# A change to a kernel

A Trainium2 kernel in raw Bass for eight cores. Each change is traced through the code before it is run; then its result is given, and at the end why.

## The inputs

From the reference program:

~~~python
kernel_name = 'mk_vit_tower_d1_tok_img768_r4_cf57db'
~~~

The reference program's inputs, by name, type and shape, before any split over the cores:

~~~text
x: float32 [32, 96, 96, 3]
L0_tok_W: float32 [768, 192]
L0_tok_b: float32 [192]
L0_tok_emb_table: float32 [38, 192]
L0_attn_w_qkv: float32 [576, 192]
L0_attn_w_proj: float32 [192, 192]
L0_attn_b_proj: float32 [192]
L0_ffn_ln1_g: float32 [192]
L0_ffn_ln1_b: float32 [192]
L0_ffn_in_proj_w: float32 [576, 192]
L0_ffn_in_proj_b: float32 [576]
L0_ffn_out_proj_w: float32 [192, 192]
L0_ffn_out_proj_b: float32 [192]
L0_ffn_ln2_g: float32 [192]
L0_ffn_ln2_b: float32 [192]
L0_ffn_router_w: float32 [8, 192]
L0_ffn_router_b: float32 [8]
L0_ffn_w1: float32 [8, 192, 768]
L0_ffn_b1: float32 [8, 768]
L0_ffn_w2: float32 [8, 768, 192]
L0_ffn_b2: float32 [8, 192]
~~~

## The kernel

This version passes the check below. Parts that the changes do not touch are left out, as marked.

~~~python
from contextlib import ExitStack
import numpy as np
import concourse.bass as bass
from concourse import mybir
F32 = mybir.dt.float32
ALU = mybir.AluOpType
ACT = mybir.ActivationFunctionType
AX = mybir.AxisListType
CORES, IMAGES, GRID, PATCH, D = 8, 32, 6, 16, 192
OWN = IMAGES // CORES
OTHERS = IMAGES - OWN
NPATCH = GRID * GRID
TOK = NPATCH + 1
S = TOK + 1
PADS = 64 - TOK
PD = PATCH * PATCH * 3
PC = PD // 128
PIECES = 3
KB = D // 2
OT = 2
PER = OWN // OT
OR = PER * S
XT = 8
XR = OTHERS * NPATCH // XT
TILES = OT + XT
TILE_ROWS = [OR] * OT + [XR] * XT
OWN_COLS = OWN * S
TR = PER * TOK
MC = OWN * TOK
COLS = OWN_COLS + OTHERS * NPATCH
H, DH = 12, 16
HU = 3
NU = H // HU
NG = NU // 2
R = HU * S
UW = 64
UNITS = IMAGES * NU
ITERS = 6
NP = H // 2
HG = H // 4
HP = 128
ALPHA = float(min(np.roots([1.0, 7.0, 15.0, 13.0]).real))
BETA = 7.0 + ALPHA
SHIFT = 13.0 / ALPHA / BETA
STEP = 0.25 * ALPHA * BETA
GROUPS = 4
E, DFF = 8, 768
FC = DFF // 128
EU = E * FC
RING = 12
H_BANKS = 6
FIRST_BLOCK = 8
BLOCKS = [range(0, FIRST_BLOCK)] + [range(j, min(j + H_BANKS, EU)) for j in range(FIRST_BLOCK, EU, H_BANKS)]
KC = D // 64
OUT_ROWS = [slice(0, 32), slice(32, TOK)]
def hidden_bank(j):
    return j % 4 if j < FIRST_BLOCK else (j - FIRST_BLOCK) % H_BANKS
SPREAD = 3
WARM_UP = 7
PE_LEAD = 125
FILL = {(0, 3): 3, (1, 3): 2, (0, 9): 7, (1, 9): 2, (0, 10): 2, (1, 12): 3}
GELU_FILL = 6
LATE = [(0, 11), (1, 11), (1, 12)]
EPS = 1e-5
SCALE = DH ** -0.5
ROOT = float(np.float32(np.sqrt(PADS)))
BIG = 3.0e38
CHUNK_TILES = 2
CHUNK_IMAGES = CHUNK_TILES * XR // NPATCH
CHUNKS = [(0, OWN, 0, OT)] + [(OWN + i * CHUNK_IMAGES, CHUNK_IMAGES, OT + i * CHUNK_TILES, CHUNK_TILES)
                              for i in range(XT // CHUNK_TILES)]
HALVES = 2
KEY_IMAGES = OWN + 2 * CHUNK_IMAGES
def key_image(img):
    return img if img < OWN else OWN + (img - OWN) % (2 * CHUNK_IMAGES)
HALF_ROWS = [slice(0, 64), slice(64, 128)]
BATCHES = [(0, OWN, g, 0) for g in range(NG)]
# ... lines 78 to 81 left out
def last_batch(chunk):
    return max(b for b, batch in enumerate(BATCHES) if batch[3] == chunk)
BATCH_UNITS = [n * HALVES for _, n, _, _ in BATCHES]
UNIT0 = [sum(BATCH_UNITS[:b]) for b in range(len(BATCHES))]
OWN_UNITS = OWN * NU
PAIRS = len(BATCHES) // NG
SUM_ROWS = 64 + HU * PAIRS
SUM_COLS = max(BATCH_UNITS) * S
C_ID = 0
C_SHIFT = C_ID + 128
C_W = C_SHIFT + S
C_HEAD = C_W + 1
C_ONE = C_HEAD + HU
C_HALF = C_ONE + 128
C_STACK = C_HALF + 1
C_SEL = C_STACK + 64
C_COLS = C_SEL + 64 + HU * (PAIRS - 1)
def build(nc, pat_own, pat_oth, w_tok, pos, b_tok, consts, wqk1, wv1, wproj1, bproj1, wqk2, bq2, bk2, wv2, bv2,
          wproj2, bproj2, affine, affine2, router, b_router, w1, w2, b1, b2, pick, out):
    with ExitStack() as ctx:
        embedding = ExitStack()
        scoring = ExitStack()
        def sb(name, shape, stack=ctx):
            return stack.enter_context(nc.sbuf_tensor(f"{name}_sb", shape, F32))
        def sem(name):
            return ctx.enter_context(nc.semaphore(name))
        def sems(name, n):
            return [sem(f"{name}{i}") for i in range(n)]
# ... lines 110 to 116 left out
        X = [sb(f"x_{s}", [128, NP, S]) for s in range(OWN)]
        V = [sb(f"v_{s}", [128, NP, S]) for s in range(OWN)]
        W = [sb(f"w_{s}", [128, NP, S]) for s in range(OWN)]
# ... lines 120 to 213 left out
        ps = ctx.enter_context(nc.psum_tensor("ps", [128, 8, 512], F32))
        bank = [ps[:, i, :] for i in range(8)]
# ... lines 216 to 221 left out
        def at2_bank(t, s):
            return chain_bank[t][(0, 3)[s % PER]]
# ... lines 224 to 258 left out
        cmb_done, cmbt_ps, cmbt_sb, cb_ps, cb_sb0, cb_sb1 = (sem("cmb_done"), sem("cmbt_ps"), sem("cmbt_sb"), sem("cb_ps"),
                                                             sem("cb_sb0"), sem("cb_sb1"))
        h_ps, gelu_done, hc_done, down_done, yt_sb, yo_ps, outs_done = (
            sem("h_ps"), sem("gelu_done"), sem("hc_done"), sem("down_done"), sems("yt_sb", OT), sem("yo_ps"),
            sem("outs_done"))
        hacc_done = sem("hacc_done")
        cmbt_zero, warm_done, v2_end, yt_zero = sem("cmbt_zero"), sem("warm_done"), sem("v2_end"), sem("yt_zero")
        block = ctx.enter_context(nc.Block())
        GROUP_PIECES = HALVES + HU
        QK_PIECES = NG * GROUP_PIECES
        class Steps:
            def __init__(self, eng, sem_):
                self.eng, self.sem, self.n = eng, sem_, 0
            def done(self, ins):
                self.n += 1
                ins.then_inc(self.sem, 1)
            def wait(self):
                self.eng.wait_ge(self.sem, self.n)
        def tokens(ap):
            return ap.rearrange("p (s n) -> p s n", n=S)[:, :, 0:TOK]
        def token_cols(t):
            return slice(t * TR, (t + 1) * TR)
        def cols(i):
            return slice(i * OR, (i + 1) * OR) if i < OT else slice(OWN_COLS + (i - OT) * XR, OWN_COLS + (i - OT + 1) * XR)
        def wide(ap, n):
            return ap.unsqueeze(2).to_broadcast([ap.shape[0], ap.shape[1], n])
        def pairs(b):
            return b[0:HP, 0:NP * S].rearrange("p (a n) -> p a n", n=S)
        def images_of(t):
            return range(t * PER, (t + 1) * PER)
        def unit_view(b, n, w=S):
            return b[0:R, 0:n * w].rearrange("p (a n) -> p a n", n=w)
        PE_ORDER = ("E0 E1 E2 T0 W4 E3 T1 Q0 T2 E4 T3 S0 Q1 E5 S1 T4 E6 S2 T5 M0 Q2 M1 E7 S3 T6 E8 S4 T7 M2 "
                    "Q3 M3 E9 S5 T8 S6 T9 M4 Q4 M5 B14 V0 B15 B16 A0 B17 A1 M6 V1 G0 G1 G2 M7 M8 G3").split()
        DVE_ORDER = ("F0 F1 B0 F2 B1 F3 B2 B3 F4 S0 S1 B4 N0 N1 F5 S2 S3 B5 N2 N3 F6 S4 S5 B6 N4 N5 F7 S6 S7 B7 N6 N7 F8 S8 S9 "
                     "B8 N8 N9 F9 S10 S11 B9 N10 S12 S13 N11 A0 N12 N13 S14 S15 S16 S17 N14 N15 N16 N17").split()
        ACT_ORDER = ("T0 T1 Q0 T2 T3 X0 X1 Q1 T4 X2 X3 T5 X4 X5 Q2 T6 X6 X7 T7 X8 X9 Q3 T8 X10 X11 T9 Z0 Z1 Z2 X12 X13 Q4 Z3 X14 "
                     "X15 A0 X16 X17 A1 V0 G0 G1 G2 G3").split()
        POOL_ORDER = "R2 R3 R4 C0 N0 N1 R5 N2 N3 R6 N4 N5 R7 N6 N7 R8 N8 N9 R9 N10 N11 N12 N13 H0 H1 N14 N15 N16 N17".split()
        SEQUENCE = [("I", t, k) for k in range(2 * ITERS) for t in range(OT)]
        SEQUENCE += [("C", 0, 0), ("C", 0, 1), ("C", 1, 0), ("C", 1, 1)]
        for k in range(2, 11):
            SEQUENCE += [("C", 0, k), ("C", 1, k)]
        def spread_copy(copy, i):
            n = min(SPREAD, E - i * SPREAD)
            return copy(cb[:, i * SPREAD:i * SPREAD + n, :],
                        spread_bank[i][:, 0:n * MC].rearrange("p (e n) -> p e n", e=n))
        def out_features(copy, t):
            return copy(yt[:, :, t * OR:(t + 1) * OR].rearrange("p c (s n) -> p c s n", n=S)[:, :, :, 0:TOK],
                        y_bank[:, 0:KC * MC].rearrange("p (c s n) -> p c s n", c=KC, n=TOK)[:, :, t * PER:(t + 1) * PER, :])
        def run_sequence(inverse, chain):
            for kind, t, k in SEQUENCE:
                if kind == "I":
                    inverse(t, k)
                else:
                    chain(t, k)
        def run_experts(units, down, chain):
            for n, block_units in enumerate(BLOCKS):
                units(block_units)
                if n == 0:
                    for t, k in LATE:
                        chain(t, k)
                elif down:
                    down(BLOCKS[n - 1])
            if down:
                down(BLOCKS[-1])
        def run(order, steps):
            for step in order:
                steps[step[0]](int(step[1:]))
# ... lines 328 to 375 left out
        def _(pe):
            mm = nc.tensor.matmul
            def tr(dst, src, n):
                return nc.tensor.transpose(dst, src, ident[0:n, 0:n])
            def keep_busy(free_bank, n):
                for _ in range(n):
                    mm(free_bank[:, 0:128], idle[:, 0:128], idle[:, 0:128], start=True, stop=True)
            def fill(free_bank, n):
                for _ in range(n):
                    mm(free_bank[:, 0:256], idle[:, 0:128], idle[:, 0:256], start=True, stop=True)
# ... lines 386 to 390 left out
            def embed(i):
                if i > 0:
                    pe.wait_ge(patches_in[i], 16)
                if i >= 2:
                    pe.wait_ge(h_done, i - 1)
                m = TILE_ROWS[i]
                for k in range(PC):
                    if i == 0 and k % (PC // PIECES) == 0:
                        pe.wait_ge(tok_in[k // (PC // PIECES)], 32)
                    src = pt_own[:, i, k, :] if i < OT else pt_oth[:, i - OT, k, :]
                    last = mm(emb_bank[i % 2][0:m, 0:D], src, wtok[:, k, :], start=(k == 0), stop=(k == PC - 1))
                last.then_inc(emb_ps, 1)
            def turn(i):
                if i == 0:
                    pe.wait_ge(consts_in, 16)
                pe.wait_ge(xn_done, i + 1)
                if i >= 1:
                    pe.wait_ge(xt_sb, i)
                m = TILE_ROWS[i]
                tr(tr_bank[0:KB, 0:m], xn[0:m, i % 2, 0:KB], m)
                tr(tr_bank[0:KB, 128:128 + m], xn[0:m, i % 2, KB:D], m).then_inc(xt_ps, 1)
# ... lines 412 to 439 left out
            def scores(pair):
                for g in range(NG):
                    batch_scores(NG * pair + g)
            def sums(pair):
                pe.wait_ge(en_done, NG * (pair + 1))
                for g, rows in enumerate(HALF_ROWS):
                    b = NG * pair + g
                    n = BATCH_UNITS[b]
                    mm(cs_bank[rows, 0:n * S], sel[pair], ex[:, UNIT0[b]:UNIT0[b] + n, :].rearrange("p u n -> p (u n)"),
                       start=(pair == 0), stop=(pair == PAIRS - 1)).then_inc(cs_ps, 1)
            def own_rows(s):
                return slice(s % PER * 64, s % PER * 64 + S)
            def own_at(pair):
                pe.wait_ge(an_done, 2)
                if pair == 0:
                    pe.wait_ge(cleared, OWN - 1)
                for t in range(NU):
                    for s in range(pair * PER, (pair + 1) * PER):
                        last = mm(at_bank[pair][own_rows(s), t * R:(t + 1) * R], an[:, s, t, :], ident[0:R, 0:R],
                                  start=True, stop=True)
                last.then_inc(at_ps, 1)
            def own_v(pair):
                if pair == 0:
                    pe.wait_ge(attn1_in, ATTN1_IN)
                    pe.wait_ge(qk_sb, QK_PIECES * (len(CHUNKS) - 1) + GROUP_PIECES)
                for k in range(2):
                    for s in range(pair * PER, (pair + 1) * PER):
                        last = mm(qk_bank[0][own_rows(s), pair * D:(pair + 1) * D], xt[:, k, s * S:(s + 1) * S], wv[0][k][:, :],
                                  start=(k == 0), stop=(k == 1))
                last.then_inc(v_ps, 1)
            def own_gram(s):
                pe.wait_ge(at_sb, 1 if s == 0 else OT)
                if s >= 2:
                    pe.wait_ge(gram_sb, s - 1)
                for h in range(H):
                    p, rows = h // 2, slice(h % 2 * 64, h % 2 * 64 + S)
                    last = mm(emb_bank[s % 2][rows, p * S:(p + 1) * S], at[own_rows(s), s // PER, h, :],
                              at[own_rows(s), s // PER, h, :], start=True, stop=True)
                last.then_inc(gram_ps, 1)
            def own_u(s):
                if s < 2:
                    pe.wait_ge(sub_done, len(BATCHES) - 1 + s)
                if s == 0:
                    pe.wait_ge(v_sb, 1)
                for h in range(H):
                    p, rows = h // 2, slice(h % 2 * 64, h % 2 * 64 + S)
                    last = mm(u_bank[s][rows, p * DH:(p + 1) * DH], at[own_rows(s), s // PER, h, :], vs[own_rows(s), s // PER, h * DH:(h + 1) * DH],
                              start=True, stop=True)
                last.then_inc(u_ps, 1)
# ... lines 489 to 498 left out
            def taken(sem_, n):
                pe.wait_ge(sem_, n)
                pe.sem_inc(sem_, -n)
            def products(s, left, right, seen=None):
                for h in range(H):
                    p, half, rows = h // 2, HALF_ROWS[h % 2], slice(h % 2 * 64, h % 2 * 64 + S)
                    last = mm(inv_bank[s][rows, p * S:(p + 1) * S], left[half, p, :], right[half, p, :], start=True, stop=True)
                    if h == 0 and seen:
                        last.then_inc(seen, 1)
                last.then_inc(half_ps[s], 1)
            def square(s):
                taken(x_done[s], 1)
                products(s, X[s], X[s], x_seen[s])
            def multiply(s):
                taken(vw_done[s], 2)
                products(s, V[s], W[s])
            def project(src, l, t, dst):
                n = (NG, HG)[l]
                for g in range(n):
                    last = mm(dst, src[:, t, g, :], wproj[l][:, g, :], start=(g == 0), stop=(g == n - 1))
                return last
            def features(t, dst):
                tr(dst[0:KB, 0:OR], xn2[:, t, 0:KB], OR)
                return tr(dst[0:KB, OR:2 * OR], xn2[:, t, KB:D], OR)
            def values2(t, i):
                tok = slice((t * PER + i) * S, (t * PER + i + 1) * S)
                dst = chain_bank[t][1][0:S, i * D:(i + 1) * D]
                mm(dst, x2[0][:, tok], wv[1][0][:, :], start=True, stop=False)
                mm(dst, x2[1][:, tok], wv[1][1][:, :], start=False, stop=True).then_inc(v2_ps[t], 1)
            def chain(t, k):
                C = chain_bank[t]
# ... lines 530 to 641 left out
            def down(units):
                if units.start == 0:
                    pe.wait_ge(w2_in, 16 * E)
                    for c in range(KC):
                        mm(y_bank[0:64, c * MC:(c + 1) * MC], b2t[:, c * 64:(c + 1) * 64], cmbt[:, :],
                           start=(c == 0), stop=False)
                for j in range(units.start, units.stop, 2):
                    pe.wait_ge(hc_done, j + 2)
                    for c in range(KC):
                        for i, rows in enumerate(HALF_ROWS):
                            e, f = (j + i) // FC, (j + i) % FC
                            last = mm(y_bank[rows, c * MC:(c + 1) * MC], w2t[:, e, f * D + c * 64:f * D + (c + 1) * 64],
                                      ht[:, (j + i) % RING, :], start=(j == 0 and i == 1 and c == 0), stop=(j + 2 == EU and c == KC - 1))
                            if c == KC - 1:
                                last.then_inc(down_done, 1)
            with nc.Fori(0, ITERS, 1, engines=[pe.engine]):
                for s in range(OWN):
                    square(s)
                for s in range(OWN):
                    multiply(s)
            def busy_chain(t, k):
                keep_busy(y_bank if k > 9 else bank[3], FILL.get((t, k), 0))
                chain(t, k)
            run_sequence(lambda t, k: None, busy_chain)
            run_experts(hidden, down, busy_chain)
            for t in range(OT):
                pe.wait_ge(yt_sb[t], 1)
                tok = slice(t * OR, (t + 1) * OR)
                for c in range(KC):
                    last = mm(out_bank[t][0:OR, c * 64:(c + 1) * 64], yt[:, c, tok], stack, start=True, stop=True)
                last.then_inc(yo_ps, 1)
        @block.scalar
        def _(act):
            def copy(dst, src, scale=1.0):
                return nc.scalar.activation(dst, src, ACT.Copy, scale=scale)
            def turned(i):
                act.wait_ge(xt_ps, i + 1)
                m = TILE_ROWS[i]
                copy(xt[:, :, cols(i)], tr_bank[0:KB, 0:256].rearrange("p (k n) -> p k n", k=2)[:, :, 0:m]).then_inc(xt_sb, 1)
            def qk(chunk):
                first, n, _, _ = CHUNKS[chunk]
                toks = (0, S) if chunk == 0 else (1, TOK)
                width = n * (toks[1] - toks[0])
                if chunk == 0:
                    act.wait_ge(consts_in, 16)
                    act.wait_ge(zeroed, 2)
                if chunk >= 3:
                    act.wait_ge(sc_ps, last_batch(chunk - 2) + 1)
                for g in range(NG):
                    act.wait_ge(qk_ps, chunk * NG + g + 1)
                    keys, queries = [qk_bank[g][:, i * width:(i + 1) * width].rearrange("p (b n) -> p b n", b=n) for i in range(2)]
                    for half, rows in enumerate(HALF_ROWS):
                        place = key_image(first)
                        copy(kt[rows, g, place:place + n, half, toks[0]:toks[1]], keys[rows]).then_inc(qk_sb, 1)
                    for h in range(HU):
                        copy(qm[:, g, first:first + n, h, toks[0]:toks[1]], queries, head[h]).then_inc(qk_sb, 1)
            def exp(b):
                act.wait_ge(sub_done, b + 1)
                part = ex[:, UNIT0[b]:UNIT0[b] + BATCH_UNITS[b], :]
                nc.scalar.activation(part, part, ACT.Exp, scale=SCALE).then_inc(exp_done, 1)
            def own_at(pair):
                act.wait_ge(at_ps, pair + 1)
                copy(at[0:64 + S, pair, :, :], at_bank[pair][0:64 + S, 0:H * S].rearrange("p (h n) -> p h n", n=S)).then_inc(at_sb, 1)
            def own_v(_):
                act.wait_ge(v_ps, OT)
                copy(vs[:, :, :], qk_bank[0][0:64 + S, 0:OT * D].rearrange("p (s n) -> p s n", s=OT)).then_inc(v_sb, 1)
            def own_g(s):
                act.wait_ge(gram_ps, s + 1)
                copy(gall[s][0:HP, :, :], pairs(emb_bank[s % 2])).then_inc(gram_sb, 1)
            def own_u(s):
                if s == 0:
                    act.wait_ge(zeroed3, 1)
                act.wait_ge(u_ps, s + 1)
                for h in range(2):
                    rows = slice(h * 64, h * 64 + S)
                    copy(ubd[rows, s, :, h * DH:(h + 1) * DH],
                         u_bank[s][rows, 0:NP * DH].rearrange("p (a n) -> p a n", n=DH)).then_inc(u_sb, 1)
            def clear(s):
                if s < 2:
                    act.wait_ge(h_done, TILES)
                else:
                    act.wait_ge(*((xt_sb, TILES) if s == 2 else (qk_sb, QK_PIECES * len(CHUNKS))))
                copy(inv_bank[s][:, 0:NP * S], idle[:, 0:NP * S]).then_inc(cleared, 1)
            run(ACT_ORDER, {"Z": clear, "T": turned, "Q": qk, "X": exp, "A": own_at, "V": own_v, "G": own_g})
            def inverse(t, k):
                if t == k == 0:
                    act.wait_ge(cinv_done, 1)
                    act.wait_ge(gram_sb, OWN)
                    for s in (1, 3):
                        copy(X[s][0:HP, :, :], gall[s][0:HP, :, :], cinv[0:HP, :]).then_inc(x_done[s], 1)
                    for s in range(PER):
                        own_u(s)
                if k % 2 == 1:
                    for s in images_of(t):
                        act.wait_ge(half_ps[s], k + 1)
                        copy(X[s][0:HP, :, :], pairs(inv_bank[s]), STEP).then_inc(x_done[s], 1)
            def affine_out(dst, src, c, done):
                nc.scalar.activation(dst, src, ACT.Identity, bias=aff[:, c + 1:c + 2], scale=aff[:, c:c + 1]).then_inc(done, 1)
            def chain(t, k):
                C = chain_bank[t]
                tok = slice(t * OR, (t + 1) * OR)
                images = slice(t * PER, (t + 1) * PER)
                if k == 0:
                    act.wait_ge(nt_ps, t + 1)
                    copy(nt[:, t, :, :], C[0][0:KB, 0:NG * OR].rearrange("p (g n) -> p g n", g=NG)).then_inc(nt_sb, 1)
                    if t == 0:
                        own_u(PER)
                if k == 3:
                    act.wait_ge(x2_ps, t + 1)
                    if t == 0:
                        act.wait_ge(attn2_in, ATTN2_IN)
                    affine_out(x2[0][:, tok], C[0][0:KB, 0:OR], 0, x2_sb)
                    affine_out(x2[1][:, tok], C[0][0:KB, OR:2 * OR], 2, x2_sb)
                if k == 4:
                    act.wait_ge(qk2_ps, NG * t + 1)
                    keys, queries = [C[2][:, i * OR:(i + 1) * OR].rearrange("p (b n) -> p b n", n=S) for i in range(2)]
                    if t == 0:
                        act.wait_ge(zeroed2, 1)
                    for half, rows in enumerate(HALF_ROWS):
                        nc.scalar.activation(kt2[rows, 0, images, half, :], keys[rows], ACT.Identity, bias=bk[rows, 0:1])\
                            .then_inc(qk2_sb0, 1)
                    for h in range(HU):
                        nc.scalar.activation(qm2[:, 0, images, h, :], queries, ACT.Identity, bias=bq[:, 0, h:h + 1], scale=head[h])\
                            .then_inc(qk2_sb0, 1)
                if k == 5:
                    act.wait_ge(sub2_done, t + 1)
                    nc.scalar.activation(ex2[:, t, :, :], ex2[:, t, :, :], ACT.Exp, scale=SCALE).then_inc(exp2_done, 1)
                if k == 6:
                    if t == 0:
                        for i in range(OT):
                            act.wait_ge(v2_ps[i], PER)
                            copy(v2[:, i * PER:(i + 1) * PER, 0:D],
                                 chain_bank[i][1][0:S, 0:PER * D].rearrange("p (s n) -> p s n", s=PER)).then_inc(v2_sb, 1)
                    act.wait_ge(at2_ps, PER * t + 1)
                    copy(at[0:TOK, t * PER, :, :], at2_bank(t, 0)[0:TOK, 0:H * S].rearrange("p (h n) -> p h n", n=S))\
                        .then_inc(at2_sb[0], 1)
                if k == 7:
                    act.wait_ge(ot_ps, t + 1)
                    copy(ot[:, t, :, :], C[2][:, 0:HG * OR].rearrange("p (g n) -> p g n", g=HG)).then_inc(ot_sb, 1)
                if k == 9:
                    act.wait_ge(xm_ps, t + 1)
                    if t == 0:
                        act.wait_ge(moe_in, MOE_IN)
                    for c in range(KC):
                        nc.scalar.activation(xm[:, c, token_cols(t)].rearrange("p (s n) -> p s n", n=TOK),
                                             tokens(C[1][:, c * OR:(c + 1) * OR]), ACT.Identity,
                                             bias=aff2[:, 2 * c + 1:2 * c + 2], scale=aff2[:, 2 * c:2 * c + 1]).then_inc(xm_sb, 1)
                if k == 10:
                    act.wait_ge(lsh_done, t + 1)
                    nc.scalar.activation(pe8[0:TR, t, :], lsh[0:TR, t, :], ACT.Exp).then_inc(pe8_done, 1)
                if k == 11:
                    act.wait_ge(cmbt_ps, t + 1)
                    if t == 0:
                        act.wait_ge(cmbt_zero, 1)
                    copy(cmbt[0:E, token_cols(t)], C[2][0:E, 0:TR]).then_inc(cmbt_sb, 1)
                if k == 12:
                    for i in range(0, -(-E // SPREAD), 2):
                        act.wait_ge(cb_ps, i + 1)
                        spread_copy(copy, i).then_inc(cb_sb0, 1)
            def gelu(units):
                for j in units:
                    e, f = j // FC, j % FC
                    act.wait_ge(h_ps, j + 1)
                    if j >= RING:
                        act.wait_ge(down_done, j - RING + 1)
                    nc.scalar.activation(ht[:, j % RING, :], h_bank[hidden_bank(j)][:, 0:MC], ACT.Gelu, bias=b1t[:, e, f:f + 1])\
                        .then_inc(gelu_done, 1)
            run_sequence(inverse, chain)
            nc.scalar.activation(warm[:, :], idle[0:1, 0:1], ACT.Gelu).then_inc(warm_done, 1)
            act.wait_ge(warm_done, 1)
            run_experts(gelu, None, chain)
            act.wait_ge(down_done, EU)
            act.wait_ge(yt_zero, 1)
            for t in range(OT):
                out_features(copy, t).then_inc(yt_sb[t], 1)
            for t in range(OT):
                act.wait_ge(outs_done, t + 1)
                for rows in OUT_ROWS:
                    nc.scalar.dma_start(out[t * PER + 1, rows, :], outs[S + rows.start:S + rows.stop, t, :]).then_inc(out_done, 16)
        @block.vector
        def _(dve):
            VE = nc.vector
            st = Steps(dve, dve_step)
            def front(i):
                m = TILE_ROWS[i]
                pattern = 0 if i < OT else 1 + (i - OT) % 2
                h = hown[:, i, :] if i < OT else hx[:, i % 2, :]
                dve.wait_ge(emb_ps, i + 1)
                if i in (0, OT):
                    dve.wait_ge(pos_ready[i // OT], 1)
                if i >= OT + 2:
                    dve.wait_ge(xn_done, i - 1)
                VE.tensor_tensor(h, emb_bank[i % 2][0:m, 0:D], posb[0:m, pattern, :], ALU.add).then_inc(h_done, 1)
                dve.wait_ge(h_done, i + 1)
                st.done(VE.bn_stats(stats[0:m, i % 2, :], h))
                st.wait()
                VE.bn_aggr(mv[0:m, i % 2, :], stats[0:m, i % 2, :]).then_inc(var_done, 1)
            def back(i):
                m, p = TILE_ROWS[i], i % 2
                h = hown[:, i, :] if i < OT else hx[:, p, :]
                dve.wait_ge(rstd_done, i + 1)
                if i >= 2:
                    dve.wait_ge(xt_ps, i - 1)
                VE.tensor_scalar(xn[0:m, p, :], h, mv[0:m, p, 0:1], rstd[0:m, p:p + 1], ALU.subtract, ALU.mult).then_inc(xn_done, 1)
            def shift(b):
                n, u0 = BATCH_UNITS[b], UNIT0[b]
                src = unit_view(sc_bank[b % 2], n)
                dve.wait_ge(sc_ps, b + 1)
                st.done(VE.tensor_reduce(mx[:, u0:u0 + n], src, axis=AX.X, op=ALU.max))
                st.wait()
                VE.tensor_tensor(ex[:, u0:u0 + n, :], src, wide(mx[:, u0:u0 + n], S), ALU.subtract).then_inc(sub_done, 1)
            def norm(b):
                n, u0 = BATCH_UNITS[b], UNIT0[b]
                us = slice(u0, u0 + n)
                dve.wait_ge(exp_done, b + 1)
                st.done(VE.tensor_reduce(zs[:, us], ex[:, us, :], axis=AX.X, op=ALU.add))
                st.wait()
                st.done(VE.scalar_tensor_tensor(zr[:, us], ex[:, us, S - 1], float(PADS - 1), zs[:, us], ALU.mult, ALU.add))
                st.wait()
                VE.reciprocal(rz[:, us], zr[:, us]).then_inc(rz_done, 1)
                dve.wait_ge(rz_done, b + 1)
                st.done(VE.tensor_tensor(rowsum[:, us], zr[:, us], rz[:, us], ALU.mult))
            def own_a(_):
                dve.wait_ge(consts_in, 16)
                for g in range(NG):
                    dve.wait_ge(en_done, g + 1)
                    units = ex[:, UNIT0[g]:UNIT0[g] + BATCH_UNITS[g], :].rearrange("p (s k) n -> p s k n", k=HALVES)
                    st.done(VE.tensor_scalar(an[:, :, g * HALVES:(g + 1) * HALVES, :], units, wcol, None, ALU.mult))
                st.wait()
                for g in range(NG):
                    pad = an[:, :, g * HALVES:(g + 1) * HALVES, S - 1]
                    VE.tensor_scalar(pad, pad, ROOT, None, ALU.mult).then_inc(an_done, 1)
            def own_u(s):
                dve.wait_ge(zeroed3, 1)
                dve.wait_ge(u_ps, s + 1)
                for h in range(2):
                    rows = slice(h * 64, h * 64 + S)
                    VE.tensor_copy(ubd[rows, s, :, h * DH:(h + 1) * DH],
                                   u_bank[s][rows, 0:NP * DH].rearrange("p (a n) -> p a n", n=DH)).then_inc(u_sb, 1)
            VE.memset(idle[:, :], 0.0).then_inc(idle_ready, 1)
            st.done(VE.memset(red[:, :], 0.0))
            run(DVE_ORDER, {"F": front, "B": back, "S": shift, "N": norm, "A": own_a})
            st.wait()
            st.done(VE.tensor_reduce(red[:, 0:1], rowsum[:, :], axis=AX.X, op=ALU.max))
            st.wait()
            VE.tensor_scalar(diag[:, 0, :], ident[0:R, 0:R], red[:, 0:1], None, ALU.mult).then_inc(diag_done, 1)
            dve.wait_ge(cs_ps, len(BATCHES))
            st.done(VE.tensor_reduce(red[0:SUM_ROWS, 1:2], cs_bank[0:SUM_ROWS, 0:SUM_COLS], axis=AX.X, op=ALU.max))
            st.wait()
            VE.tensor_scalar(diag[:, 1, :], ident[0:R, 0:R], red[:, 1:2], None, ALU.mult).then_inc(diag_done, 1)
            dve.wait_ge(spread_ps, 1)
            st.done(VE.tensor_reduce(fin[:, 0:2], spread_max[:, 0:2 * R].rearrange("p (a n) -> p a n", n=R), axis=AX.X, op=ALU.max))
            st.wait()
            st.done(VE.tensor_tensor(fin[:, 2:3], fin[:, 0:1], fin[:, 1:2], ALU.mult))
            st.wait()
            VE.reciprocal(cinv[:, :], fin[:, 2:3]).then_inc(cinv_done, 1)
            dve.wait_ge(cinv_done, 1)
            st.done(VE.memset(lg[:, :, E:2 * E], -BIG))
            st.done(VE.memset(top2[:, :, 2:8], -BIG))
            def inverse(t, k):
                n = k // 2
                if t == k == 0:
                    dve.wait_ge(gram_sb, OWN)
                    for s in (0, 2):
                        VE.tensor_scalar(X[s][0:HP, :, :], gall[s][0:HP, :, :], cinv[0:HP, :], None, ALU.mult).then_inc(x_done[s], 1)
                if k % 2 == 0:
                    for s in images_of(t):
                        dve.wait_ge(half_ps[s], k + 1)
                        VE.scalar_tensor_tensor(W[s][0:HP, :, :], pairs(inv_bank[s]), 1.0 / ALPHA, X[s][0:HP, :, :],
                                                ALU.mult, ALU.add).then_inc(vw_done[s], 1)
                        dve.wait_ge(r_done[s], n + 1)
                        VE.scalar_tensor_tensor(V[s][0:HP, :, :], pairs(inv_bank[s]), -1.0 / BETA, V[s][0:HP, :, :],
                                                ALU.mult, ALU.add).then_inc(vw_done[s], 1)
            def moments(t, src, after_, count):
                dve.wait_ge(after_, count)
                st.done(VE.bn_stats(stat2[:, t, :], src))
                st.wait()
                VE.bn_aggr(mv2[:, t, :], stat2[:, t, :]).then_inc(var2_done[t], 1)
            def normalize(t, dst, src, rs, rs_done, nth, done):
                dve.wait_ge(rs_done, nth)
                VE.tensor_scalar(dst, src, mv2[:, t, 0:1], rs[:, t:t + 1], ALU.subtract, ALU.mult).then_inc(done, 1)
            def chain(t, k):
                C = chain_bank[t]
                tok = slice(t * OR, (t + 1) * OR)
                images = slice(t * PER, (t + 1) * PER)
                if k == 0 and t == 0:
                    own_u(OWN - 1)
                if k == 1:
                    dve.wait_ge(hown_b, OT)
                    dve.wait_ge(proj_ps, t + 1)
                    VE.tensor_tensor(h2[:, t, :], hown[:, t, :], C[1][0:OR, 0:D], ALU.add).then_inc(h2_done, 1)
                    moments(t, h2[:, t, :], h2_done, t + 1)
                if k == 2:
                    normalize(t, xn2[:, t, :], h2[:, t, :], rs2, rstd2_done[t], 1, xn2_done)
                if k == 2 and t == 0:
                    dve.wait_ge(bias_ps, 1)
                    VE.tensor_tensor(bproj[1][:, :], bproj[1][:, :], chain_bank[1][2][0:OR, 0:D], ALU.add).then_inc(bias_sb, 1)
                if k == 3:
                    normalize(t, u[:, t, :], h2[:, t, :], rsu, rstdu_done[t], 1, u_done)
                if k == 4:
                    dve.wait_ge(attn2_in, ATTN2_IN)
                    dve.wait_ge(qk2_ps, NG * t + 2)
                    keys, queries = [C[3][:, i * OR:(i + 1) * OR].rearrange("p (b n) -> p b n", n=S) for i in range(2)]
                    if t == 0:
                        dve.wait_ge(zeroed2, 1)
                    for half, rows in enumerate(HALF_ROWS):
                        VE.tensor_scalar(kt2[rows, 1, images, half, :], keys[rows], bk[rows, 1:2], None, ALU.add).then_inc(qk2_sb1, 1)
                    for h in range(HU):
                        VE.tensor_scalar(qm2[:, 1, images, h, :], queries, head[h], bq[:, 1, h:h + 1], ALU.mult, ALU.add)\
                            .then_inc(qk2_sb1, 1)
                if k == 5:
                    dve.wait_ge(sc2_ps, t + 1)
                    src = pair_bank[t][0:R, :, 0:GROUPS * S].rearrange("p b (u n) -> p b u n", n=S)[:, :, :, 0:TOK]
                    most = mx2[:, t, :].rearrange("p (b u) -> p b u", b=2)
                    st.done(VE.tensor_reduce(most, src, axis=AX.X, op=ALU.max))
                    st.wait()
                    VE.tensor_tensor(ex2[:, t, :, :].rearrange("p (b u) n -> p b u n", b=2), src,
                                    most.unsqueeze(3).to_broadcast([R, 2, GROUPS, TOK]), ALU.subtract).then_inc(sub2_done, 1)
                if k == 6:
                    dve.wait_ge(exp2_done, t + 1)
                    st.done(VE.tensor_reduce(zs2[:, t, :], ex2[:, t, :, :], axis=AX.X, op=ALU.add))
                    st.wait()
                    st.done(VE.reciprocal(rz2[:, t, :], zs2[:, t, :]))
                    st.wait()
                    exps = ex2[:, t, :, :].rearrange("p (g s k) n -> p s g k n", g=NG, k=HALVES)
                    scale = rz2[:, t, :].rearrange("p (g s k) -> p s g k", g=NG, k=HALVES)
                    for i in range(PER):
                        dst = an[:, t * PER + i, :, 0:TOK].rearrange("p (g k) n -> p g k n", g=NG)
                        VE.tensor_tensor(dst, exps[:, i], scale[:, i].unsqueeze(3).to_broadcast([R, NG, HALVES, TOK]), ALU.mult)\
                            .then_inc(an2_done, 1)
                if k == 7:
                    dve.wait_ge(at2_ps, PER * t + 2)
                    VE.tensor_copy(at[0:TOK, t * PER + 1, :, :], at2_bank(t, 1)[0:TOK, 0:H * S].rearrange("p (h n) -> p h n", n=S))\
                        .then_inc(at2_sb[1], 1)
                if k == 8:
                    dve.wait_ge(ub_done, t + 1)
                    dve.wait_ge(mix_ps, t + 1)
                    VE.tensor_tensor(xp[:, t, :], ub[:, t, :], C[0][0:OR, 0:D], ALU.add).then_inc(xp_done, 1)
                    moments(t, xp[:, t, :], xp_done, t + 1)
                if k == 9:
                    once = xp[:, t, :].rearrange("p (c n) -> p c n", c=KC)
                    normalize(t, xd[:, t, :, :, :], once.unsqueeze(2).to_broadcast([OR, KC, 2, 64]), rs2, rstd2_done[t], 2, xm_n)
                if k == 10:
                    dve.wait_ge(moe_in, MOE_IN)
                    dve.wait_ge(router_ps, t + 1)
                    st.done(VE.tensor_tensor(lg[0:TR, t, 0:E], C[2][0:TR, 0:E], br[0:TR, :], ALU.add))
                    st.wait()
                    st.done(VE.max(top8[0:TR, t, :], lg[0:TR, t, 0:E]))
                    st.wait()
                    VE.tensor_scalar(lsh[0:TR, t, :], lg[0:TR, t, 0:E], top8[0:TR, t, 0:1], None, ALU.subtract).then_inc(lsh_done, 1)
                    st.done(VE.tensor_copy(top2[0:TR, t, 0:2], top8[0:TR, t, 0:2]))
                    st.wait()
                    st.done(VE.match_replace(lrep[0:TR, t, :], top2[0:TR, t, :], lg[0:TR, t, :], BIG))
                    st.wait()
                    st.done(VE.tensor_tensor(chosen[0:TR, t, :], lrep[0:TR, t, 0:E], lg[0:TR, t, 0:E], ALU.not_equal))
                if k == 11:
                    dve.wait_ge(pe8_done, t + 1)
                    st.wait()
                    st.done(VE.tensor_tensor(psel[0:TR, t, :], pe8[0:TR, t, :], chosen[0:TR, t, :], ALU.mult))
                    st.wait()
                    st.done(VE.tensor_reduce(psum1[0:TR, t:t + 1], psel[0:TR, t, :], axis=AX.X, op=ALU.add))
                    st.wait()
                    st.done(VE.reciprocal(pinv1[0:TR, t:t + 1], psum1[0:TR, t:t + 1]))
                    st.wait()
                    VE.tensor_scalar(cmb[0:TR, t, :], psel[0:TR, t, :], pinv1[0:TR, t:t + 1], None, ALU.mult).then_inc(cmb_done, 1)
                if k == 12:
                    dve.wait_ge(cb_ps, 2)
                    spread_copy(VE.tensor_copy, 1).then_inc(cb_sb1, 1)
            def weigh(units):
                if units.start == 0:
                    dve.wait_ge(cb_sb0, 2)
                    dve.wait_ge(cb_sb1, 1)
                for j in units:
                    dve.wait_ge(gelu_done, j + 1)
                    VE.tensor_tensor(ht[:, j % RING, :], ht[:, j % RING, :], cb[:, j // FC, :], ALU.mult).then_inc(hc_done, 1)
            run_sequence(inverse, chain)
            for t, k in LATE:
                chain(t, k)
            run_experts(weigh, None, lambda t, k: None)
            for t in range(OT):
                dve.wait_ge(hacc_done, t + 1)
                dve.wait_ge(yo_ps, t + 1)
                VE.tensor_tensor(outs[:, t, :], hacc[:, t, :], out_bank[t][0:OR, 0:D], ALU.add).then_inc(outs_done, 1)
        @block.gpsimd
        def _(pool):
            G = nc.gpsimd
            def inv_sqrt(dst, ve, var, nth, var_done, veps_done, rstd_done, factor=None, eps=EPS):
                pool.wait_ge(var_done, nth)
                if factor:
                    G.tensor_scalar(ve, var, factor, eps, ALU.mult, ALU.add).then_inc(veps_done, 1)
                else:
                    G.tensor_scalar(ve, var, eps, None, ALU.add).then_inc(veps_done, 1)
                pool.wait_ge(veps_done, nth)
                G.tensor_tensor(dst, ve, minus_half[0:dst.shape[0], :], ALU.pow).then_inc(rstd_done, 1)
            def tile(i):
                m, p = TILE_ROWS[i], i % 2
                inv_sqrt(rstd[0:m, p:p + 1], veps[0:m, p:p + 1], mv[0:m, p, 1:2], i + 1, var_done, veps_done, rstd_done)
            def softmax(b):
                us = slice(UNIT0[b], UNIT0[b] + BATCH_UNITS[b])
                pool.wait_ge(rz_done, b + 1)
                G.tensor_tensor(ex[:, us, :], ex[:, us, :], wide(rz[:, us], S), ALU.mult).then_inc(en_done, 1)
            def class_token(_):
                pool.wait_ge(qk_sb, QK_PIECES)
                for g in range(NG):
                    G.tensor_copy(qm[:, g, OWN:, :, 0], qm[:, g, 0, :, 0].unsqueeze(1).to_broadcast([128, OTHERS, HU]))\
                        .then_inc(cls_done, 1)
                    G.tensor_copy(kt[:, g, OWN:, :, 0], kt[:, g, 0, :, 0].unsqueeze(1).to_broadcast([128, KEY_IMAGES - OWN, HALVES])).then_inc(cls_done, 1)
            G.memset(kt[:, :, :, :, :], 0.0).then_inc(zeroed, 1)
            G.memset(qm[:, :, OWN:, :, S - 1], 0.0).then_inc(zeroed, 1)
            G.memset(kt2[:, :, :, :, :], 0.0).then_inc(zeroed2, 1)
            G.memset(ubd[:, :, :, :], 0.0).then_inc(zeroed3, 1)
            G.memset(cmbt[:, :], 0.0).then_inc(cmbt_zero, 1)
            pool.wait_ge(pos_in[0], 32)
            G.tensor_tensor(posb[:, 0, :], posb[:, 0, :], btok[:, 0, :], ALU.add).then_inc(pos_ready[0], 1)
            pool.wait_ge(consts_in, 16)
            tile(0)
            tile(1)
            pool.wait_ge(pos_in[1], 32)
            G.tensor_tensor(posb[:, 1:3, :], posb[:, 1:3, :], btok[:, 1:3, :], ALU.add).then_inc(pos_ready[1], 1)
            def residual(t):
                if t == 0:
                    pool.wait_ge(attn1_in, ATTN1_IN)
                pool.wait_ge(xn_done, t + 1)
                G.tensor_tensor(hown[:, t, :], hown[:, t, :], bproj[0][:, :], ALU.add).then_inc(hown_b, 1)
            run(POOL_ORDER, {"R": tile, "C": class_token, "N": softmax, "H": residual})
            def inverse(t, k):
                if k % 2 == 0:
                    for s in images_of(t):
                        pool.wait_ge(x_seen[s], k // 2 + 1)
                        G.tensor_tensor(V[s][0:HP, :, :], X[s][0:HP, :, :], shift_eye.unsqueeze(1).to_broadcast([HP, NP, S]), ALU.add)\
                            .then_inc(r_done[s], 1)
            def chain(t, k):
                if k == 1:
                    inv_sqrt(rs2[:, t:t + 1], ve2[:, t:t + 1], mv2[:, t, 1:2], 1, var2_done[t], veps2_done[t], rstd2_done[t],
                             1 + EPS, EPS * EPS)
                if k == 2:
                    inv_sqrt(rsu[:, t:t + 1], veu[:, t:t + 1], mv2[:, t, 1:2], 1, var2_done[t], vepsu_done[t], rstdu_done[t])
                if k == 8:
                    inv_sqrt(rs2[:, t:t + 1], ve2[:, t:t + 1], mv2[:, t, 1:2], 2, var2_done[t], veps2_done[t], rstd2_done[t])
                if k == 3:
                    if t == 0:
                        G.memset(v2[:, :, D:D + DH], 0.0).then_inc(v2_end, 1)
                    pool.wait_ge(bias_sb, 1)
                    pool.wait_ge(u_done, t + 1)
                    G.tensor_tensor(ub[:, t, :], u[:, t, :], bproj[1][:, :], ALU.add).then_inc(ub_done, 1)
                if k == 10:
                    pool.wait_ge(xp_done, t + 1)
                    G.tensor_tensor(hacc[:, t, :], h2[:, t, :], xp[:, t, :], ALU.add).then_inc(hacc_done, 1)
                    if t == OT - 1:
                        G.memset(yt[:, :, :].rearrange("p c (s n) -> p c s n", n=S)[:, :, :, S - 1], 0.0).then_inc(yt_zero, 1)
            run_sequence(inverse, chain)
def core_images(c):
    return [(c * OWN + i) % IMAGES for i in range(IMAGES)]
def kernel(**inputs):
    import concourse.bacc as bacc
    from concourse.bass_utils import run_bass_kernel_spmd
    a = {k: np.asarray(v) for k, v in inputs.items()}
    f = np.float32
    x = a["x"].reshape(IMAGES, GRID, PATCH, GRID, PATCH, 3).transpose(0, 1, 3, 2, 4, 5).reshape(IMAGES, NPATCH, PD)
    def by_feature(rows):
        return rows.reshape(rows.shape[0], PC, 128).transpose(2, 1, 0)
    emb = a["L0_tok_emb_table"]
    pos, b_tok = np.zeros((2, 128, 3, D), f)
    for b in range(PER):
        pos[b * S:b * S + TOK, 0] = emb[0:TOK]
        b_tok[b * S + 1:b * S + TOK, 0] = a["L0_tok_b"]
    for p in range(2):
        pos[0:XR, 1 + p] = emb[[1 + (p * XR + r) % NPATCH for r in range(XR)]]
        b_tok[0:XR, 1 + p] = a["L0_tok_b"]
    consts = np.zeros((128, C_COLS), f)
    consts[:, C_ID:C_ID + 128] = np.eye(128, dtype=f)
    consts[:, C_W] = 1
    consts[:, C_ONE:C_ONE + 128] = 1
    consts[:, C_HALF] = -0.5
    consts[:, C_STACK:C_STACK + 64] = np.tile(np.eye(64, dtype=f), (2, 1))
    for half in range(2):
        consts[half * 64:half * 64 + S, C_SHIFT:C_SHIFT + S] = SHIFT * np.eye(S, dtype=f)
    for h in range(HU):
        rows = slice(h * S, (h + 1) * S)
        consts[rows, C_SEL + HU * (PAIRS - 1) + h] = 1
        consts[h * S + S - 1, C_SEL + HU * (PAIRS - 1) + h] = PADS
        consts[h * S + S - 1, C_W] = ROOT
        for half in range(2):
            consts[half * 64 + h * DH:half * 64 + (h + 1) * DH, C_HEAD + h] = 1
    pick = np.zeros((128, E, 128), f)
    pick[range(E), range(E)] = 1
    UF = HU * DH
    def qk_columns(w):
        o = np.zeros((w.shape[1], 2 * NG, 128), f)
        for g in range(NG):
            for kind in range(2):
                for half in range(2):
                    r0 = (1 - kind) * D + (2 * g + half) * UF
                    o[:, 2 * g + kind, half * 64:half * 64 + UF] = w[r0:r0 + UF].T
        return o
    def qk_layout(w):
        return qk_columns(w)
    def v_dense(w):
        return w[2 * D:].T
    def proj_dense(w):
        return w.T.reshape(NG, KB, D).transpose(1, 0, 2)
    def by_head(rows):
        o = np.zeros((4, 32, HG, rows.shape[1]), f)
        o[:, 0:DH] = rows.reshape(HG, 4, DH, rows.shape[1]).transpose(1, 2, 0, 3)
        return o.reshape(128, HG, rows.shape[1])
    wq, wi, bi = a["L0_attn_w_qkv"], a["L0_ffn_in_proj_w"], a["L0_ffn_in_proj_b"]
    b2d = qk_layout(bi.reshape(3 * D, 1))[0]
    bk2 = np.stack([b2d[2 * g] for g in range(NG)], axis=1)
    bq2 = np.zeros((128, NG, HU), f)
    for g in range(NG):
        for h in range(HU):
            for half in range(2):
                rows = slice(half * 64 + h * DH, half * 64 + (h + 1) * DH)
                bq2[rows, g, h] = b2d[2 * g + 1][rows]
    affine, affine2 = np.zeros((KB, 4), f), np.zeros((128, 2 * KC), f)
    for n, name in enumerate(("g", "b")):
        v1, v2 = a["L0_ffn_ln1_" + name], a["L0_ffn_ln2_" + name]
        for k in range(2):
            affine[:, 2 * k + n] = v1[k * KB:(k + 1) * KB]
        for c in range(KC):
            affine2[:, 2 * c + n] = np.tile(v2[c * 64:(c + 1) * 64], 2)
    b2 = np.zeros((128, D), f)
    b2[0:E] = a["L0_ffn_b2"]
    w1 = a["L0_ffn_w1"].reshape(E, KC, 64, FC // 2, 2, 128).transpose(0, 4, 2, 3, 1, 5).reshape(E, 128, FC // 2, KC, 128)
    shared = {
        "w_tok": a["L0_tok_W"].reshape(PC, 128, D).transpose(1, 0, 2), "pos": pos, "b_tok": b_tok, "consts": consts,
        "wqk1": qk_layout(wq), "wv1": v_dense(wq), "wproj1": proj_dense(a["L0_attn_w_proj"]),
        "bproj1": np.tile(a["L0_attn_b_proj"], (OR, 1)),
        "wqk2": qk_layout(wi), "bq2": bq2, "bk2": bk2, "wv2": v_dense(wi),
        "bv2": by_head(np.tile(bi[2 * D:, None], (1, OR))),
        "wproj2": by_head(a["L0_ffn_out_proj_w"].T), "bproj2": np.tile(a["L0_ffn_out_proj_b"], (OR, 1)), "affine": affine,
        "affine2": affine2, "router": a["L0_ffn_router_w"].T.reshape(KC, 64, E).transpose(1, 0, 2), "b_router": np.tile(a["L0_ffn_router_b"], (OR, 1)),
        "w1": w1, "w2": a["L0_ffn_w2"].reshape(E, FC, 128, D).transpose(0, 2, 1, 3).reshape(E, 128, FC * D),
        "b1": a["L0_ffn_b1"].reshape(E, FC, 128).transpose(2, 0, 1), "b2": b2, "pick": pick,
    }
    shared = {k: np.ascontiguousarray(v) for k, v in shared.items()}
    in_maps = []
    for c in range(CORES):
        imgs = core_images(c)
        own = np.zeros((OWN, S, PD), f)
        own[:, 1:TOK] = x[imgs[0:OWN]]
        own = own.reshape(OT, OR, PD)
        oth = x[imgs[OWN:]].reshape(XT, XR, PD)
        in_maps.append({**shared,
                        "pat_own": np.ascontiguousarray(np.stack([by_feature(own[t]) for t in range(OT)], axis=1)),
                        "pat_oth": np.ascontiguousarray(np.stack([by_feature(oth[t]) for t in range(XT)]))})
    nc = bacc.Bacc("TRN2", target_bir_lowering=False, num_devices=CORES)
    aps = {k: nc.dram_tensor(k, v.shape, F32, kind="ExternalInput").ap() for k, v in in_maps[0].items()}
    out = nc.dram_tensor("out", (OWN, TOK, D), F32, kind="ExternalOutput").ap()
    build(nc, out=out, **aps)
    r = run_bass_kernel_spmd(nc, in_maps, core_ids=list(range(CORES)))
    return np.concatenate([r.results[c]["out"] for c in range(CORES)], axis=0)
~~~

## The check

Each version is built for the chip and then run in the instruction-level simulator with its race detector on. The run must end, and the outputs must be finite and agree with the reference within bounds. A version can fail by a data race, a semaphore race, a deadlock, NaN or inf, wrong values, a read of memory that it has not written, or a refusal by the build. The simulator fills memory that was never written with NaN and refuses most reads of bytes that still belong to an earlier tile.

## Change 1, to the kernel above

~~~diff
--- before.py
+++ after.py
@@ -812,8 +812,7 @@
             run_experts(gelu, None, chain)
             act.wait_ge(down_done, EU)
             act.wait_ge(yt_zero, 1)
-            for t in range(OT):
-                out_features(copy, t).then_inc(yt_sb[t], 1)
+            out_features(copy, 0).then_inc(yt_sb[0], 1)
             for t in range(OT):
                 act.wait_ge(outs_done, t + 1)
                 for rows in OUT_ROWS:
@@ -1018,6 +1017,9 @@
             for t, k in LATE:
                 chain(t, k)
             run_experts(weigh, None, lambda t, k: None)
+            dve.wait_ge(down_done, EU)
+            dve.wait_ge(yt_zero, 1)
+            out_features(VE.tensor_copy, 1).then_inc(yt_sb[1], 1)
             for t in range(OT):
                 dve.wait_ge(hacc_done, t + 1)
                 dve.wait_ge(yo_ps, t + 1)
@@ -1078,7 +1080,7 @@
                     inv_sqrt(rsu[:, t:t + 1], veu[:, t:t + 1], mv2[:, t, 1:2], 1, var2_done[t], vepsu_done[t], rstdu_done[t])
                 if k == 8:
                     inv_sqrt(rs2[:, t:t + 1], ve2[:, t:t + 1], mv2[:, t, 1:2], 2, var2_done[t], veps2_done[t], rstd2_done[t])
-                if k == 3:
+                if k == 5:
                     if t == 0:
                         G.memset(v2[:, :, D:D + DH], 0.0).then_inc(v2_end, 1)
                     pool.wait_ge(bias_sb, 1)
~~~

### Trace

1. The diff, hunk by hunk.
 - Hunk 1 (scalar tail): the loop over `OT` becomes one `out_features(copy, 0).then_inc(yt_sb[0], 1)`. It touches `y_bank`, `yt` and `yt_sb[0]`.
 - Hunk 2 (vector tail): adds waits on `down_done` and `yt_zero`, then `out_features(VE.tensor_copy, 1).then_inc(yt_sb[1], 1)`. It touches `y_bank`, `yt` and `yt_sb[1]`.
 - Hunk 3 (gpsimd chain): the `v2` memset and the `ub` add move from `k == 3` to `k == 5`. It touches `v2_end`, `bias_sb`, `u_done` and `ub_done`.

2. Hunk 3, the stream. `SEQUENCE` ends with C(0,0), C(0,1), C(1,0), C(1,1), then C(0,k), C(1,k) for k = 2..10. Pool's chain has branches at 1, 2, 3, 8 and 10 before, and at 1, 2, 5, 8 and 10 after. Nothing else of Pool's sits at 3, 4 or 5. Both versions issue: `rsu` for t=0, `rsu` for t=1, the `v2` memset, `ub` for t=0, `ub` for t=1, then `rs2` for the second time. The Pool stream is the same instruction by instruction, so the hunk cannot add a cycle or delay `v2_end` at run time.

3. Hunk 2, semaphore counts. `down` increments `down_done` when `c == KC - 1`, once for each of the two halves, so each pair j gives 2. Over EU = 48 units the first pair brings it to 2, the pair at j=24 to 26, and the last to 48. `wait_ge(down_done, EU)` is therefore met exactly at the end, by DVE and ACT alike, and nothing printed decrements it. `yt_zero` reaches 1 at Pool's k=10, t=1. `yt_sb[0]` and `yt_sb[1]` each get one increment, and PE waits for 1 on each. Counts agree.

4. Can the DVE wait block itself? The last `down` needs `hc_done` = 48, which comes from `weigh`. `run_experts(weigh, ...)` stands before the new wait, so all 48 are issued first. PE's output products need `yt_sb`, and DVE's final add needs `yo_ps` after that. No cycle.

5. Operand of the DVE copy. The source is `y_bank[:, 0:444]` viewed as [128, 3, 4, 37] and sliced to images 2..3, giving [128, 3, 2, 37]. The destination is `yt` columns `t * OR:(t + 1) * OR` = 76..151, also [128, 3, 2, 37], fp32 in SBUF. One PSUM input and an fp32 SBUF output are legal for VectorE.

6. Do the `yt` writes meet? ACT writes columns 0..75 without the pads at n=37, DVE writes 76..151 without the pads, and Pool wrote the pads before `yt_zero`. The byte ranges are disjoint, and PE waits for each `yt_sb[t]` before reading `yt[:, c, tok]`. Closed by those waits.

7. Do the PSUM reads meet? KC * MC = 3 * 148 = 444 fp32 columns, 1776 bytes, inside one 2 KiB bank. Image t=0 uses columns 0..73, 148..221 and 296..369. Image t=1 uses 74..147, 222..295 and 370..443. The columns are disjoint, but both reads cover all 128 partitions, so all four quadrants of the same bank.

8. Does anything order those two reads? ACT runs `wait_ge(down_done, EU)`, `wait_ge(yt_zero, 1)`, then reads. DVE runs the same two waits, then reads. DVE waits on neither `yt_sb[0]` nor another increment of that ACT copy, and ACT waits on nothing of DVE's copy: its next wait is `outs_done`, after the read. The 48th `down_done` increment releases both together, since `yt_zero` was raised earlier. The Trainium skill, "PSUM — Partial Sum Buffer", states that ScalarE and VectorE on one bank × quadrant at once raise `PSUM_COLLISION`, read against read included and with disjoint columns too. The removed loop kept both reads on one FIFO engine.

9. Do the printed splits elsewhere share a bank? `spread_copy` gives ACT i=0 and 2 and DVE i=1, each with its own `spread_bank[i]`. At chain k=4 ACT takes C[2] and DVE takes C[3]. `at2_bank` uses index 0 for ACT and 3 for DVE. Those splits go by bank, while the new one goes by columns within a bank.

10. Remaining place: PE writes `out_bank[0]` after `yt_sb[0]`, possibly while DVE still reads `y_bank`. Before, it could do so while ACT was still copying t=1. The definition of `out_bank` is left out, so no finding rests on it.

11. Weighing: the Pool move is inert, and counts, operands and SBUF ranges close. The unordered ACT and DVE reads of `y_bank` share a bank and all quadrants and are released by one increment. The expected first failure is a PSUM bank conflict at the tail. The remaining doubt is whether the detector reports two reads.

Verdict before the run: it fails with a data race (chance of passing: 17 in 100).

### Result

The version failed with a data race.

~~~text
PsumBankConflict: PSUM bank conflict (core 0): DVE READ(ps) and the earlier Activation READ(ps) both use PSUM bank 7, partitions 0-31, and nothing orders them: the earlier instruction is Activation instruction #207 and engine DVE is only synchronized with Activation instructions through #206.
Prior Instruction I-1794 : ACT Activation wait:S[yt_zero]>=1 out=[dt.float32@yt_sb_set:[[456, 128], [152, 3], [38, 2], [1, 37]]] in=[dt.float32@ps_set+3584:[[4096, 128], [148, 3], [1, 74]], 0, 1, 0] func=ActivationFunctionType.Copy  update:S[yt_sb0]++1
Current Instruction I-2472 : DVE TensorCopy wait:S[yt_zero]>=1 out=[dt.float32@yt_sb_set+76:[[456, 128], [152, 3], [38, 2], [1, 37]]] in=[dt.float32@ps_set+3658:[[4096, 128], [148, 3], [1, 74]]]  update:S[yt_sb1]++1
~~~

## Trying a fix

Steps 7 and 8 found this fault: Activation instruction #207 and the DVE TensorCopy both read PSUM bank 7, while DVE knows Activation only through #206. DVE must wait for #207's own increment, `yt_sb[0]`; this keeps the copy on DVE.

~~~diff
--- before.py
+++ after.py
@@ -1020,4 +1020,5 @@
             dve.wait_ge(down_done, EU)
             dve.wait_ge(yt_zero, 1)
+            dve.wait_ge(yt_sb[0], 1)
             out_features(VE.tensor_copy, 1).then_inc(yt_sb[1], 1)
             for t in range(OT):
~~~

`yt_sb[0]` rises when the ACT copy completes, so the two reads of bank 7 become ordered. No cycle arises: that copy needs `down_done` and `yt_zero`, and DVE has issued every `weigh` product before waiting. PE may still write `out_bank[0]` beside the read for t=1, but the passing version left that pair equally unordered. The count stays 1 with two waiters. The small remaining risk is an effect in left-out lines. Chance of passing: 95 in 100.

The patched version passed the check.

The run confirms that a wait on `yt_sb[0]` orders the two reads; the patched version was not run on a chip. The patch cures the fault and keeps the t=1 copy on DVE. It gives up the overlap of the two copies. ACT waiting on `yt_sb[1]` before its copy would order them too. The Pool move passed along with the rest.

## Why change 1 failed

The rule comes from the Trainium skill's page "PSUM — Partial Sum Buffer": ScalarE and VectorE must not access one bank × quadrant at once, read with read included, disjoint columns too. Before the change both copies stood on ScalarE, and the rule is between two engines.

A chip would be harmed if the reads overlap: the page measured `PSUM_COLLISION`, status 1004 and mostly wrong read data. This version on a chip is not run.

The trace in hindsight. The forecast was right. Step 8 decided it, on the columns and quadrants of step 7. Recounted: EU = 8 × 6 = 48, MC = 4 × 37 = 148, 3 × 148 = 444 columns or 1776 bytes. Step 8's "since `yt_zero` was raised earlier" is a likely timing that no printed wait fixes; the finding does not need it. Step 9 rests on left-out lines for which banks `spread_bank` and `chain_bank` name. Step 11's doubt, whether two reads are reported, is settled: they are. Step 2's inert Pool move stays in the patched version. Step 10's overlap of PE with the second copy also stands there, and it passed the simulator.

To carry over. When accesses to PSUM, reads or writes, are divided between two of TensorE, ScalarE and VectorE, check that the division goes by bank or quadrant, or that a semaphore orders the two accesses; disjoint columns and shared waits on the producer are not enough.
